# A change to a kernel

A Trainium2 kernel in raw Bass. Each change is traced through the code before it is run; then its result is given, and at the end why.

## The inputs

From the reference program:

~~~python
kernel_name = 'mk_flamingo_gated_d1_seqx_r8_f01f62'
~~~

The reference program's inputs, by name, type and shape:

~~~text
x: float32 [4, 256, 256]
fside_BxS2xS2_0: float32 [4, 256, 256]
ctx_1024: float32 [4, 256, 128]
g_xattn: float32 [1]
g_ffn: float32 [1]
L0_ffn_expert_wealth: float32 [8]
L0_ffn_conf_W: float32 [8, 256]
L0_ffn_conf_b: float32 [8]
L0_ffn_base_gate: float32 [256, 896]
L0_ffn_base_up: float32 [256, 896]
L0_ffn_base_down: float32 [896, 256]
L0_ffn_gate_A: float32 [8, 256, 64]
L0_ffn_gate_B: float32 [8, 64, 896]
L0_ffn_up_A: float32 [8, 256, 64]
L0_ffn_up_B: float32 [8, 64, 896]
L0_ffn_down_A: float32 [8, 896, 64]
L0_ffn_down_B: float32 [8, 64, 256]
~~~

## The kernel

This version passes the check below. Parts that the changes do not touch are left out, as marked.

~~~python
from contextlib import ExitStack
import concourse.bass as bass
from concourse import mybir
ALU = mybir.AluOpType
ACT = mybir.ActivationFunctionType
F32 = mybir.dt.float32
F32R = mybir.dt.float32r
I32 = mybir.dt.int32
U32 = mybir.dt.uint32
BF16 = mybir.dt.bfloat16
AX_X = mybir.AxisListType.X
P = 128
# ... lines 13 to 16 left out
BIG = 3.0e38
GE = 2
def pair_tiles(pairs, groups):
    return (pairs + groups * (P - 1)) // P
def products_of(m):
    def split_product(outs, hi, lo, whi, wlo, first, last):
        n = len(outs)
        for i in range(n):
            m.matmul(outs[i], hi, whi[i], start=first, stop=False, skip_group_check=True)
        for i in range(n):
            m.matmul(outs[i], hi, wlo[i], start=False, stop=False, skip_group_check=True)
        for i in range(n):
            ins = m.matmul(outs[i], lo, whi[i], start=False, stop=last, skip_group_check=True)
        return ins
    return split_product
def build(nc, x, fside, ctxw, g_xattn, g_ffn, wealth, conf_W, conf_b,
          base_gate, base_up, base_down, gate_A, gate_B, up_A, up_B, down_A, down_B, xn, gun, yg, out):
    NB, S, H = x.shape
    I2 = ctxw.shape[2]
    E, _, R = gate_A.shape
    I = base_gate.shape[1]
    ER = E * R
    SCALING = 16.0 / 64.0
    TB = S // P
    NT = NB * TB
    HC, EC, IC = H // P, ER // P, I // P
    IH = I // 2
    K = 2
    NG = K * NT
    PAIRS = NG * P
    G = E // GE
    GR = GE * R
    PT = pair_tiles(PAIRS, G)
# ... lines 50 to 53 left out
    with stack:
        def sem(name):
            return stack.enter_context(nc.semaphore(name))
        def sb(name, shape, dt=F32, scope=stack):
            return scope.enter_context(nc.sbuf_tensor(name, shape, dt))
        def ps(name, shape, dt=F32, scope=stack):
            return scope.enter_context(nc.psum_tensor(name, shape, dt))
        xs_all = sb("x_resid", [P, NT, H])
        ident = sb("ident", [P, P])
        identb = sb("identb", [P, P], BF16)
        stage1 = ExitStack()
# ... lines 65 to 71 stand in the diff
        WBg_lo = sb("WBg_lo", [P, G, I], F32R)
        WB_hi, WB_lo = (WBg_hi, WBu_hi), (WBg_lo, WBu_lo)
        WA_hi = sb("WA_hi", [P, HC, 2, G, GR], F32R)
        WA_lo = sb("WA_lo", [P, HC, 2, G, GR], F32R)
        WdA_hi = sb("WdA_hi", [P, IC, G, GR], F32R)
        WdA_lo = sb("WdA_lo", [P, IC, G, GR], F32R)
# ... lines 78 to 81 left out
        gid = sb("gid", [1, PT], I32)
        dest = sb("dest", [P, PT], I32)
        tok = sb("tok", [P, PT], I32)
        mask = sb("mask", [P, PT, GE])
# ... lines 86 to 92 left out
        with part1:
            def s1(name, shape, dt=F32):
                return sb(name, shape, dt, part1)
# ... lines 96 to 116 left out
            spread2 = s1("spread2", [P, NT])
            rstd2 = s1("rstd2", [P, NT])
            cW = s1("cW", [E, H])
            cWT_hi = s1("cWT_hi", [P, HC, E], F32R)
            cWT_lo = s1("cWT_lo", [P, HC, E], F32R)
            rows = s1("rows", [P, 2, E])
# ... lines 123 to 132 stand in the diff
            onesb = s1("onesb", [P, P], BF16)
            place = s1("place", [P, NG, G])
            placef = s1("placef", [P, NG])
# ... lines 136 to 143 stand in the diff
            fcol = s1("fcol", [P, P])
# ... lines 145 to 157 stand in the diff
            with linear:
                qT = sb("qT", [P, NB, 2, HC, S], BF16, linear)
            linear = ExitStack()
            with linear:
                atrow = sb("atrow", [P, NG, P], BF16, linear)
            sb("qT_rows", [P, NB, 2, HC, S], BF16, part1)
            x2T_hi = s1("x2T_hi", [P, NB, HC, S], F32R)
            x2T_lo = s1("x2T_lo", [P, NB, HC, S], F32R)
# ... lines 166 to 194 left out
        with psum:
            A = [ps(f"bank{i}", [P, 512], F32, psum) for i in range(8)]
# ... lines 197 to 202 left out
            pX = ps("pX", [P, 512], F32, psum)
        d_c, d_small = sem("d_c"), sem("d_small")
        d_x, d_w = [sem(f"d_x{b}") for b in range(NB)], [sem(f"d_w{b}") for b in range(NB)]
        d_xn = sem("d_xn")
# ... lines 207 to 217 left out
        s_t2, s_t2T, s_q2T, s_mm2, s_cbc, s_crow = sem("s_t2"), sem("s_t2T"), sem("s_q2T"), sem("s_mm2"), sem("s_cbc"), sem("s_crow")
        s_deq2, s_x1 = sem("s_deq2"), sem("s_x1")
        s_bg, s_bu, s_bgc, s_buc = sem("s_bg"), sem("s_bu"), sem("s_bgc"), sem("s_buc")
# ... lines 221 to 227 stand in the diff
        s_before0 = sem("s_before0")
        s_pickb, s_rank, s_atrow, s_attrib, s_sorted, s_plan = (sem("s_pickb"), sem("s_rank"), sem("s_atrow"), sem("s_attrib"),
                                                               sem("s_sorted"), sem("s_plan"))
        d_xin, d_y = sem("d_xin"), sem("d_y")
        d_bin = [sem("d_bin0"), sem("d_bin1")]
        s_gadd, s_uadd = sem("s_gadd"), sem("s_uadd")
        s_direct = sem("s_direct")
        s_xT, s_xhi, s_xlo = sem("s_xT"), sem("s_xhi"), sem("s_xlo")
        s_A, s_xac, s_xaT, s_xahi, s_xalo = sem("s_A"), sem("s_xac"), sem("s_xaT"), sem("s_xahi"), sem("s_xalo")
# ... lines 237 to 247 left out
        def add(moves, hi, lo, width):
# ... lines 249 to 270 left out
        CH_U = len(chunks)
# ... lines 272 to 274 left out
        CH_1 = len(chunks)
# ... lines 276 to 281 left out
        NCH = len(chunks)
# ... lines 283 to 285 left out
        PRE = NT - 2
# ... lines 287 to 293 left out
        def beta(b):
            return A[2 * b + 1]
# ... lines 296 to 303 left out
        def _(sp):
# ... lines 305 to 319 left out
            for b in range(NB):
                sp.wait_ge(s_sum[b], 1)
                sp.dma_start(ov[b], xs_all[:, TB * b:TB * (b + 1), :]).then_inc(d_out, 16)
            sp.wait_ge(d_out, 16 * NB)
        @block.gpsimd
        def _(pool):
            g = nc.gpsimd
            g.memset(ident[:, :], 0.0).then_inc(s_zero, 1)
            g.memset(ones[:, :], 1.0).then_inc(s_ones, 1)
            pool.wait_ge(s_zero, 1)
            g.affine_select(out=ident[:, :], in_=ident[:, :], compare_op=ALU.not_equal, fill=1.0, base=0,
                            pattern=[[-1, P]], channel_multiplier=1).then_inc(s_ident, 1)
            pool.wait_ge(s_ident, 1)
            g.tensor_copy(identb[:, :], ident[:, :]).then_inc(s_identb, 1)
            g.memset(before[:, :], 1.0).then_inc(s_before0, 1)
            pool.wait_ge(s_before0, 1)
            g.affine_select(out=before[:, :], in_=before[:, :], compare_op=ALU.is_ge, fill=0.0, base=-1,
                            pattern=[[1, P]], channel_multiplier=-1).then_inc(s_before, 1)
# ... lines 338 to 345 left out
            for i, value in enumerate((-0.5, 0.5)):
                g.memset(half[:, i, :], value).then_inc(s_half, 1)
            for e in range(E):
# ... lines 349 to 355 stand in the diff
                if n >= CH_1:
                    src = src.rearrange("p (c h) -> p c h", h=H)
                pool.wait_ge(s_whi, n + 1)
                g.tensor_tensor(lo, src, hi, ALU.subtract).then_inc(s_wlo, 1)
            lo_done = [0]
            def lo(count):
                for _ in range(count):
                    split_lo(lo_done[0])
                    lo_done[0] += 1
            def deviations(b, wide, made, root, rooted):
                ts = slice(TB * b, TB * (b + 1))
                pool.wait_ge(made, b + 1)
                g.tensor_tensor(root[:, ts], wide[:, ts], half[:, 0, 0:TB], ALU.pow).then_inc(rooted, 1)
# ... lines 369 to 372 left out
            def roots1(b):
                pool.wait_ge(s_ratio, b + 1)
                g.tensor_tensor(s_rs[:, b], tmp8[:, b, :].unsqueeze(1).to_broadcast([P, 2, HC]), half[:, :, :], ALU.pow).then_inc(s_srs, 1)
            def gated(b):
                pool.wait_ge(s_sg, b + 1)
                hq = dequantised(b)
                g.tensor_tensor(q2[:, b, 0:2, :], hq[:, :, 0:I2], hq[:, :, I2:2 * I2], ALU.mult).then_inc(s_a, 1)
            def roots2(b):
                pool.wait_ge(s_ratio2, b + 1)
                g.tensor_tensor(s_rs2[:, b], tmp4[:, b:b + 1].to_broadcast([P, 2]), half[:, :, 0], ALU.pow).then_inc(s_srs2, 1)
# ... lines 383 to 406 left out
            lo(1)
            gated(3)
            deviations2(1)
            lo(1)
            roots2(3)
            lo(4)
# ... lines 413 to 419 stand in the diff
                g.indirect_dma_start(out=xin[:, :], out_offset=None, in_=xn,
                                     in_offset=bass.IndirectOffsetOnAxis(ap=tok[:, j:j + 1], axis=0)).then_inc(d_xin, 16)
            def gather_base(j):
# ... lines 423 to 425 left out
                g.indirect_dma_start(out=bin_[:, j % 2].rearrange("p a i -> p (a i)"), out_offset=None, in_=gun,
                                     in_offset=bass.IndirectOffsetOnAxis(ap=tok[:, j:j + 1], axis=0)).then_inc(d_bin[j % 2], 16)
            def scatter(j):
                pool.wait_ge(s_yc, j + 1)
                g.indirect_dma_start(out=yg, out_offset=bass.IndirectOffsetOnAxis(ap=dest[:, j:j + 1], axis=0),
# ... lines 431 to 453 stand in the diff
                bt = slice(TB * b, TB * (b + 1))
                g.tensor_tensor(xs_all[:, bt, :], xs_all[:, bt, :], yr[:, 1, bt, :], ALU.add).then_inc(s_sum[b], 1)
        @block.scalar
        def _(act):
# ... lines 458 to 461 left out
            a.dma_start(cW[:, :], conf_W).then_inc(d_small, 16)
            a.dma_start(rows[:, 0, :], conf_b.rearrange("(a e) -> a e", a=1).to_broadcast([P, E])).then_inc(d_small, 16)
            a.dma_start(rows[:, 1, :], wealth.rearrange("(a e) -> a e", a=1).to_broadcast([P, E])).then_inc(d_small, 16)
            a.dma_start(gin[:, 0:1], g_xattn.rearrange("(a e) -> a e", a=1).to_broadcast([P, 1])).then_inc(d_small, 16)
            a.dma_start(gin[:, 1:2], g_ffn.rearrange("(a e) -> a e", a=1).to_broadcast([P, 1])).then_inc(d_small, 16)
            def split(count, end=CH_1):
                for _ in range(count):
# ... lines 469 to 471 left out
                    _, hi, _, width = chunks[n]
                    src = raw[:, n % RING, 0:width]
                    if n >= CH_1:
# ... lines 475 to 481 stand in the diff
            done = [0]
            def rows_scaled(b):
# ... lines 484 to 495 left out
            def integers_w(b):
                act.wait_ge(s_twT, b + 1)
                a.activation(qT[:, b, 1].rearrange("p c s -> p (c s)"), beta(b)[:, :], ACT.Identity, bias=rounder[:, 1:2]).then_inc(s_qw, 1)
            def scales_w(b):
                act.wait_ge(s_wbc, b + 1)
                a.copy(row_scales(b), beta(b)[:, 0:S]).then_inc(s_wrow, 1)
# ... lines 502 to 513 left out
            def scales_c(b):
                act.wait_ge(s_cbc, b + 1)
                a.copy(row_scales(b), alpha(b)[:, 0:S]).then_inc(s_crow, 1)
            def x2_hi(b):
# ... lines 518 to 526 stand in the diff
                base_store(t)
            def base_half(t, gu):
                made, copied = ((s_bg, s_bgc), (s_bu, s_buc))[gu]
                act.wait_ge(made, t + 1)
                if t >= 2 and gu == 0:
                    act.wait_ge(d_bn[t % 2], 16 * (t // 2))
                a.copy(brow[:, t % 2, gu].rearrange("p (a i) -> p a i", a=2), base_bank(t, gu)[:, :, 0:IH]).then_inc(copied, 1)
            def base_store(t):
                act.wait_ge(s_bgc, t + 1)
                act.wait_ge(s_buc, t + 1)
                a.dma_start(gun[t * P:(t + 1) * P, :], brow[:, t % 2].rearrange("p a i -> p (a i)")).then_inc(d_bn[t % 2], 16)
# ... lines 538 to 550 left out
            act.wait_ge(d_small, 80)
# ... lines 552 to 575 left out
            split(1)
            scales_w(3)
            x2_hi(0)
# ... lines 579 to 585 stand in the diff
            integers2(2)
            split(1)
# ... lines 588 to 594 stand in the diff
            base_half(1, 0)
            scales_c(3)
            split(1)
            base_half(1, 1)
            base_store(1)
# ... lines 600 to 624 stand in the diff
            split(2)
            base_half(5, 0)
# ... lines 627 to 638 stand in the diff
                    act.wait_ge(s_A, j)
                if isinstance(j, int) and j == 1:
                    act.wait_ge(s_direct, 1)
                a.copy(xT_hi[:, :, :].rearrange("p c q -> p (c q)"), pX[:, 0:H]).then_inc(s_xhi, 1)
            def xa_hi(j, first=False):
                act.wait_ge(s_xaT, j + 1)
                if not first:
                    act.wait_ge(s_u, j)
                a.copy(xaT_hi[:, :, :].rearrange("p a q -> p (a q)"), pX[:, H:H + 2 * P]).then_inc(s_xahi, 1)
            def group(j):
                src = gid[0:1, j:j + 1] if isinstance(j, int) else gid[0:1, bass.ds(j, 1)]
                return act.value_load(src, min_val=0, max_val=G - 1)
            def down_A_group(j, i, g):
                if isinstance(j, int) and j == 0:
                    act.wait_ge(s_wlo, CH_DA)
                else:
                    act.wait_ge(s_down, j)
                to, w = ((Wd_hi, WdA_hi), (Wd_lo, WdA_lo))[i]
                a.copy(to[:, :, H:H + GR], w[:, :, bass.ds(g, 1), :].rearrange("p c a r -> p c (a r)")).then_inc(s_Wd, 1)
            def silu(j):
                act.wait_ge(s_gadd, j + 1)
                a.activation(gb[:, :], gb[:, :], ACT.Silu).then_inc(s_silu, 1)
            def h_hi(j, first=False):
                act.wait_ge(s_hT, j + 1)
                if not first:
                    act.wait_ge(s_down, j)
                a.copy(hT_hi[:, :, :].rearrange("p c q -> p (c q)"),
                       pT[:, :, :].rearrange("p a q -> p (a q)")[:, 0:I]).then_inc(s_hhi, 1)
            def z_hi(j, first=False):
# ... lines 668 to 670 left out
                a.copy(zT_hi[:, :], pX[:, 0:P]).then_inc(s_zhi, 1)
            def tile(j, back2=True, back3=True, last=False):
# ... lines 673 to 676 left out
                down_A_group(j - 1, 0, g)
                down_A_group(j - 1, 1, g)
                if not last:
                    x_hi(j + 1)
# ... lines 681 to 696 stand in the diff
            tile(PT - 1, last=True)
            g = group(PT - 1)
            h_hi(PT - 1)
            z_hi(PT - 2)
            down_A_group(PT - 1, 0, g)
# ... lines 702 to 709 left out
        def _(dve):
# ... lines 711 to 713 left out
            def link(ins):
                ins.then_inc(s_chain, 1)
                chains[0] += 1
                dve.wait_ge(s_chain, chains[0])
# ... lines 718 to 793 left out
            def smooth2(b):
# ... lines 795 to 797 left out
                v.tensor_tensor(q2v, q2v, beta(b)[:, 0:2 * I2].rearrange("p (w q) -> p w q", w=2).unsqueeze(2).to_broadcast([P, 2, 2, I2]),
                                ALU.mult).then_inc(s_smooth2, 1)
# ... lines 800 to 806 left out
                v.tensor_scalar(sc2g[:, b, :], am[:, 0:TB], EPS, step[:, :], ALU.max, ALU.mult).then_inc(s_sc2g, 1)
# ... lines 808 to 815 left out
            def residual(b):
                dve.wait_ge(s_deq2, b + 1)
                xv_ = xs_all[:, 2 * b:2 * b + 2, :]
                v.tensor_tensor(xv_, xv_, dequantised(b), ALU.add).then_inc(s_x1, 1)
            def x2_lo(b):
# ... lines 821 to 831 stand in the diff
            stats1(1)
            normal1(0)
# ... lines 834 to 867 left out
            residual(1)
            dequantise1(3)
# ... lines 870 to 879 stand in the diff
            dequantise2(3)
            normal2(2)
            residual(3)
# ... lines 883 to 934 stand in the diff
            v.tensor_tensor(atrow[:, :, :], prow[:, :].unsqueeze(2).to_broadcast([P, NG, P]),
# ... lines 936 to 961 stand in the diff
            dve.wait_ge(s_share, 3)
            dve.wait_ge(d_xn, 16 * NB)
            def x_lo(j):
                dve.wait_ge(s_xhi, j + 1)
                v.tensor_tensor(xT_lo[:, :, :].rearrange("p c q -> p (c q)"), pX[:, 0:H],
                                xT_hi[:, :, :].rearrange("p c q -> p (c q)"), ALU.subtract).then_inc(s_xlo, 1)
# ... lines 968 to 972 left out
            def xa_mask(j, first=False):
                dve.wait_ge(s_A, j + 1)
                if not first:
                    dve.wait_ge(s_xaT, j)
                v.tensor_tensor(xa[:, :, :, :], pX[:, H:2 * H].rearrange("p (a e r) -> p a e r", a=2, e=GE), mask_of(j, 2),
                                ALU.mult).then_inc(s_xac, 1)
            def z_mask(j, first=False):
                dve.wait_ge(s_down, j + 1)
                if not first:
                    dve.wait_ge(s_zT, j)
                v.tensor_tensor(zb[:, :, :], pY[:, H:H + GR].rearrange("p (e r) -> p e r", e=GE), mask_of(j, 1),
                                ALU.mult).then_inc(s_zc, 1)
            def xa_lo(j):
                dve.wait_ge(s_xahi, j + 1)
                v.tensor_tensor(xaT_lo[:, :, :].rearrange("p a q -> p (a q)"), pX[:, H:H + 2 * P],
                                xaT_hi[:, :, :].rearrange("p a q -> p (a q)"), ALU.subtract).then_inc(s_xalo, 1)
            def halves(ap):
                return ap.rearrange("p (a i) -> p a i", a=2)
            def g_add(j, slot, first=False):
                dve.wait_ge(s_g, j + 1)
                if first:
                    v.tensor_copy(halves(gb[:, :]), pG[:, :, 0:IH]).then_inc(s_gadd, 1)
                    return
                dve.wait_ge(d_bin[slot], 8 * j + (0, 8)[slot])
                dve.wait_ge(s_h, j)
                v.tensor_tensor(halves(gb[:, :]), pG[:, :, 0:IH], halves(bin_[:, slot, 0, :]), ALU.add).then_inc(s_gadd, 1)
            def u_add(j, slot, first=False):
                dve.wait_ge(s_u, j + 1)
                if first:
                    v.tensor_copy(halves(hbuf[:, :]), pU[:, :, 0:IH]).then_inc(s_uadd, 1)
                    return
                dve.wait_ge(s_hT, j)
                v.tensor_tensor(halves(hbuf[:, :]), pU[:, :, 0:IH], halves(bin_[:, slot, 1, :]), ALU.add).then_inc(s_uadd, 1)
            def h_mul(j):
                dve.wait_ge(s_silu, j + 1)
                dve.wait_ge(s_uadd, j + 1)
                v.tensor_tensor(hbuf[:, :], hbuf[:, :], gb[:, :], ALU.mult).then_inc(s_h, 1)
            def h_lo(j):
                dve.wait_ge(s_hhi, j + 1)
                v.tensor_tensor(hT_lo[:, :, :].rearrange("p c q -> p (c q)"),
                                pT[:, :, :].rearrange("p a q -> p (a q)")[:, 0:I],
                                hT_hi[:, :, :].rearrange("p c q -> p (c q)"), ALU.subtract).then_inc(s_hlo, 1)
# ... lines 1015 to 1040 left out
            x_lo(1)
            for i in range(2):
                dve.wait_ge(d_bn[i], 16 * NT // 2)
            g_add(0, 0, True)
            xa_mask(1)
# ... lines 1046 to 1052 stand in the diff
                tile(j, 0)
                tile(j + 1, 1)
            tile(PT - 1, (PT - 1) % 2, last=True)
            z_lo(PT - 2)
            h_lo(PT - 1)
# ... lines 1058 to 1061 left out
            for b in range(NB):
                dve.wait_ge(d_rows[b][0], 16)
                for t in range(TB * b, TB * (b + 1)):
                    v.scalar_tensor_tensor(out=xs_all[:, t, :], in0=yr[:, 0, t, :], scalar=share[:, 0, t:t + 1],
                                           in1=xs_all[:, t, :], op0=ALU.mult, op1=ALU.add).then_inc(s_out1, 1)
# ... lines 1067 to 1074 left out
        def _(pe):
# ... lines 1076 to 1154 left out
            def logit_weights_T():
                pe.wait_ge(d_small, 80)
                pe.wait_ge(s_deq2, 1)
                for c in range(HC):
                    ins = m.transpose(beta(0)[:, c * E:(c + 1) * E], cW[:, c * P:(c + 1) * P], ident[0:E, 0:E])
                ins.then_inc(s_cWTp, 1)
            split_product = products_of(m)
            def logits(b):
                pe.wait_ge(s_x2lo, b + 1)
# ... lines 1164 to 1172 stand in the diff
                                     [Wbase_hi[:, gu, c, i * IH:(i + 1) * IH] for i in range(2)],
                                     [Wbase_lo[:, gu, c, i * IH:(i + 1) * IH] for i in range(2)], c == 0, last)
            def base_half(t, gu):
# ... lines 1176 to 1182 stand in the diff
                        pe.wait_ge(s_buc, t)
                elif gu == 0:
                    if t == TB:
                        pe.wait_ge(s_buc, t)
# ... lines 1187 to 1193 stand in the diff
                for c in range(HC):
                    if t == 0:
                        pe.wait_ge(s_wlo, 2 * (gu * HC + c + 1))
                    ins = base_product(base_bank(t, gu), gu, c, x2T_hi[:, b, c, q], x2T_lo[:, b, c, q], c == HC - 1)
                ins.then_inc(made, 1)
            def base(t):
                base_half(t, 0)
                base_half(t, 1)
# ... lines 1202 to 1261 left out
            base_half(1, 1)
            x2_T(2)
            base_half(2, 0)
            logits(2)
# ... lines 1266 to 1277 stand in the diff
            pe.wait_ge(s_before, 2)
            pe.wait_ge(s_onesb, 1)
            CNT = NG * G
            pf = pickb[:, :, :].rearrange("p g e -> p (g e)")
            m.matmul(A[7][:, 0:CNT], beforeb[:, :], pf, start=True, stop=True)
            for d in range(1, NG):
                m.matmul(A[7][:, d * G:CNT], onesb[:, :], pf[:, 0:CNT - d * G], start=False, stop=True, skip_group_check=True)
            for g in range(NG):
# ... lines 1286 to 1302 stand in the diff
            def x_T(j):
                pe.wait_ge(d_xin, 16 * (j + 1))
                for c in range(HC):
                    ins = m.transpose(pX[:, c * P:(c + 1) * P], xin[:, c * P:(c + 1) * P], ident[:, :])
                ins.then_inc(s_xT, 1)
            def project_A(j, e):
                pe.wait_ge(s_xlo, j + 1)
                for c in range(HC):
                    wsl = [w[:, c, :, bass.ds(e, 1), :].rearrange("p a g r -> p a (g r)") for w in (WA_hi, WA_lo)]
                    ins = split_product([pX[:, H:2 * H].rearrange("p (a r) -> p a r", a=2)], xT_hi[:, c, :], xT_lo[:, c, :],
                                        [wsl[0]], [wsl[1]], c == 0, c == HC - 1)
                ins.then_inc(s_A, 1)
            def xa_T(j):
                pe.wait_ge(s_xac, j + 1)
                for gu in range(2):
                    ins = m.transpose(pX[:, H + gu * P:H + (gu + 1) * P], xa[:, gu].rearrange("p e r -> p (e r)"), ident[:, :])
                ins.then_inc(s_xaT, 1)
            def expand_B(j, gu, halves_, e, first=False):
                if halves_[0] == 0:
                    if gu == 0:
                        pe.wait_ge(s_xalo, j + 1)
# ... lines 1324 to 1333 left out
            def h_T(j, first=False):
                pe.wait_ge(s_h, j + 1)
                if not first:
                    pe.wait_ge(s_hlo, j)
                for c in range(IC):
                    ins = m.transpose(pT[:, c // 4, (c % 4) * P:(c % 4 + 1) * P], hbuf[:, c * P:(c + 1) * P], ident[:, :])
                ins.then_inc(s_hT, 1)
            def down_products(j, chunks_, first=False):
# ... lines 1342 to 1357 left out
            def down_B_products(j, e):
                pe.wait_ge(s_zlo, j + 1)
                wsl = [w[:, bass.ds(e, 1), :].rearrange("p a w -> p (a w)") for w in (WdB_hi, WdB_lo)]
                split_product([pY[:, 0:H]], zT_hi[:, :], zT_lo[:, :], [wsl[0]], [wsl[1]], False, True).then_inc(s_y, 1)
            def tile(j, back2=True, last=False):
# ... lines 1363 to 1379 left out
                down_products(j - 1, range(IC - 1, IC), not back2)
                h_T(j)
            def direct(gu):
                pe.wait_ge((s_bgc, s_buc)[gu], NT)
                for c in range(HC):
# ... lines 1385 to 1404 stand in the diff
                tile(j)
                tile(j + 1)
            tile(PT - 1, last=True)
            z_T(PT - 2)
            down_B_products(PT - 2, group(PT - 2))
# ... lines 1410 to 1429 left out
    for name, rows, cols in (("normed", tokens, shape[2]), ("base_products", tokens, 2 * inputs['L0_ffn_base_gate'].shape[1]),
                             ("results", pairs + 128 * tiles, shape[2])):
# ... lines 1432 to 1436 left out
~~~

## The check

Each version is built for the chip and then run in the instruction-level simulator with its race detector on. The run must end, and the outputs must be finite and agree with the reference within bounds. A version can fail by a data race, a semaphore race, a deadlock, NaN or inf, wrong values, a read of memory that it has not written, or a refusal by the build. The simulator fills memory that was never written with NaN and refuses most reads of bytes that still belong to an earlier tile.

## Change 1, to the kernel above

~~~diff
--- before.py
+++ after.py
@@ -65,7 +65,6 @@
         with stage1:
             q1 = sb("q1", [P, 4, NB, H], F32, stage1)
             q2 = sb("q2", [P, NB, 4, I2], F32, stage1)
-            confT = sb("confT", [E, NB, S], F32, stage1)
         WBu_hi = sb("WBu_hi", [P, G, I], F32R)
         WBu_lo = sb("WBu_lo", [P, G, I], F32R)
         WBg_hi = sb("WBg_hi", [P, G, I], F32R)
@@ -123,10 +122,10 @@
             gin = s1("gin", [P, 2])
             rounder = s1("rounder", [P, 2])
             bids = s1("bids", [P, NT, E])
-            eq = s1("eq", [P, NT, E])
             pick = s1("pick", [P, K, NT, E])
             pickb = s1("pickb", [P, NG, G], BF16)
-            gp = s1("gp", [P, NG, G])
+            code = s1("code", [P, NG])
+            gnum = s1("gnum", [P, NG])
             par = s1("par", [P, NG])
             before = s1("before", [P, P])
             beforeb = s1("beforeb", [P, P], BF16)
@@ -136,8 +135,6 @@
             ptile = s1("ptile", [P, NG])
             prow = s1("prow", [P, NG])
             csum = s1("csum", [P, 3, 2 * G])
-            tiles_g = s1("tiles_g", [P, G])
-            start_g = s1("start_g", [P, G])
             icol = s1("icol", [P, P], I32)
             irow = s1("irow", [P, 1], I32)
             ipad = s1("ipad", [P, PT], I32)
@@ -145,13 +142,14 @@
             frow = s1("frow", [P, 1])
             fpad = s1("fpad", [P, PT])
             attile = s1("attile", [P, NG, PT])
-            attrib = s1("attrib", [P, NG, 4, PT], BF16)
-            sorted_ = s1("sorted", [P, 4, PT])
+            attrib = s1("attrib", [P, NG, 2, PT], BF16)
+            sorted_ = s1("sorted", [P, 2, PT])
+            second_e = s1("second_e", [P, PT])
+            empty = s1("empty", [P, PT])
             destf = s1("destf", [P, PT])
             past = s1("past", [1, PT, G])
             gidf = s1("gidf", [1, PT])
             best = s1("best", [P, 2, NT])
-            key = s1("key", [P, NT])
             tiebreak = s1("tiebreak", [P, E])
             dif = s1("dif", [P, NT])
             linear = ExitStack()
@@ -221,7 +219,7 @@
         d_bn = [sem("d_bn0"), sem("d_bn1")]
         s_var2, s_rstd2, s_x2 = sem("s_var2"), sem("s_rstd2"), sem("s_x2")
         s_x2Tp, s_x2hi, s_x2lo, s_cWTp, s_cWT = sem("s_x2Tp"), sem("s_x2hi"), sem("s_x2lo"), sem("s_cWTp"), sem("s_cWT")
-        s_confT, s_confTc, s_conf = sem("s_confT"), sem("s_confTc"), sem("s_conf")
+        s_confT, s_gid = sem("s_confT"), sem("s_gid")
         s_logit, s_sig, s_dif, s_share = sem("s_logit"), sem("s_sig"), sem("s_dif"), sem("s_share")
         s_zero, s_warm, s_rounder, s_half, s_eps = sem("s_zero"), sem("s_warm"), sem("s_rounder"), sem("s_half"), sem("s_eps")
         s_before, s_onesb, s_iota = sem("s_before"), sem("s_onesb"), sem("s_iota")
@@ -349,7 +347,7 @@
                 g.memset(tiebreak[:, e:e + 1], float(E - e)).then_inc(s_tiebreak, 1)
             g.iota(icol[:, :], pattern=[[1, P]], base=0, channel_multiplier=0).then_inc(s_iota, 1)
             g.iota(irow[:, :], pattern=[[1, 1]], base=0, channel_multiplier=1).then_inc(s_iota, 1)
-            g.iota(ipad[:, :], pattern=[[P, PT]], base=PAIRS, channel_multiplier=1).then_inc(s_iota, 1)
+            g.iota(ipad[:, :], pattern=[[P, PT]], base=PAIRS + P, channel_multiplier=1).then_inc(s_iota, 1)
             def split_lo(n):
                 _, hi, lo, width = chunks[n]
                 src = raw[:, n % RING, 0:width]
@@ -413,7 +411,7 @@
             deviations2(2)
             lo(1)
             deviations2(3)
-            lo(CH_1 - lo_done[0])
+            lo(CH_U - lo_done[0])
             def gather(j):
                 if j:
                     pool.wait_ge(s_xT, j)
@@ -431,23 +429,24 @@
                                      in_=yb[:, :], in_offset=None).then_inc(d_y, 16)
             pool.wait_ge(s_plan, 1)
             pool.wait_ge(d_xn, 16 * NB)
-            pool.wait_ge(s_share, 3)
             gather(0)
+            lo(5)
             gather(1)
+            lo(CH_1 - lo_done[0])
+            pool.wait_ge(s_buc, NT)
+            for n in range(CH_1, NCH):
+                split_lo(n)
+            gather(2)
             for i in range(2):
                 pool.wait_ge(d_bn[i], 16 * NT // 2)
             pool.wait_ge(s_direct, 1)
             gather_base(1)
             gather_base(2)
-            for n in range(CH_1, NCH):
-                split_lo(n)
-            for j in range(1, PT + 3):
-                if 2 <= j < PT:
+            for j in range(3, PT + 3):
+                if j < PT:
                     gather(j)
-                if 3 <= j < PT:
                     gather_base(j)
-                if j >= 3:
-                    scatter(j - 3)
+                scatter(j - 3)
             for b in range(0, NB, 2):
                 pool.wait_ge(s_out1, TB * (b + 1))
                 pool.wait_ge(s_second, b // 2 + 1)
@@ -475,7 +474,7 @@
                         src = src.rearrange("p (c h) -> p c h", h=H)
                     if n == CH_U:
                         act.wait_ge(d_xn, 16 * NB)
-                        act.wait_ge(s_conf, 1)
+                        act.wait_ge(s_logit, NB)
                     act.wait_ge(d_raw[n % RING], landed[n])
                     a.copy(hi, src).then_inc(s_whi, 1)
                     done[0] += 1
@@ -518,9 +517,6 @@
                 act.wait_ge(s_x2Tp, b + 1)
                 a.dma_start(xn[b * S:(b + 1) * S, :].rearrange("(t p) h -> p t h", p=P), q1[:, 0:2, b, :]).then_inc(d_xn, 16)
                 a.copy(x2T_hi[:, b].rearrange("p c s -> p (c s)"), alpha(b)[:, :]).then_inc(s_x2hi, 1)
-            def conf_rows(b):
-                act.wait_ge(s_confT, b + 1)
-                a.copy(confT[:, b, :], beta(b)[0:E, 0:S]).then_inc(s_confTc, 1)
             def base_out(t):
                 for gu in range(2):
                     base_half(t, gu)
@@ -579,7 +575,6 @@
             split(1)
             silu1(3)
             split(2)
-            conf_rows(0)
             scaled2(2)
             base_half(0, 0)
             x2_hi(1)
@@ -588,7 +583,6 @@
             scaled2(3)
             base_half(0, 1)
             base_store(0)
-            conf_rows(1)
             scales_c(2)
             integers2(3)
             split(1)
@@ -600,25 +594,23 @@
             split(1)
             x2_hi(2)
             base_half(2, 0)
-            conf_rows(2)
             x2_hi(3)
             a.activation(warm[:, :], gates[:, 0:1], ACT.Sigmoid).then_inc(s_warm, 1)
             base_half(2, 1)
             base_store(2)
-            conf_rows(3)
             split(1)
-            act.wait_ge(s_logit, 1)
-            a.activation(bids[:, :, :], bids[:, :, :], ACT.Sigmoid).then_inc(s_sig, 1)
+            act.wait_ge(s_logit, NB)
+            a.activation(A[4][:, 0:NT * E], bids[:, :, :].rearrange("p t e -> p (t e)"), ACT.Sigmoid).then_inc(s_sig, 1)
             split(2)
             base_half(3, 0)
             split(1)
             base_half(3, 1)
             base_store(3)
-            split(2)
-            base_half(4, 0)
             act.wait_ge(s_dif, 1)
             a.activation(share[:, 0, :], dif[:, :], ACT.Sigmoid).then_inc(s_share, 1)
             a.activation(share[:, 1, :], dif[:, :], ACT.Sigmoid, scale=-1.0).then_inc(s_share, 1)
+            split(1)
+            base_half(4, 0)
             split(2)
             base_half(4, 1)
             base_store(4)
@@ -627,12 +619,6 @@
             split(2)
             base_half(5, 1)
             base_store(5)
-            split(CH_1)
-            for t in range(PRE, NT):
-                base_out(t)
-            act.wait_ge(s_plan, 1)
-            act.wait_ge(d_xn, 16 * NB)
-            act.wait_ge(s_share, 3)
             def x_hi(j):
                 act.wait_ge(s_xT, j + 1)
                 if not (isinstance(j, int) and j == 0):
@@ -681,16 +667,30 @@
                 silu(j)
                 if not last:
                     xa_hi(j + 1)
+            base_half(6, 0)
+            act.wait_ge(s_plan, 1)
+            act.wait_ge(d_xn, 16 * NB)
             x_hi(0)
+            split(CH_1)
+            base_half(6, 1)
+            base_store(6)
+            base_half(7, 0)
             xa_hi(0, first=True)
+            base_half(7, 1)
+            base_store(7)
             a.activation(warm[:, :], gates[:, 0:1], ACT.Silu).then_inc(s_warm, 1)
+            split(NCH - CH_1, NCH)
+            act.wait_ge(s_gid, 1)
+            g = group(0)
+            down_A_group(0, 0, g)
+            down_A_group(0, 1, g)
             x_hi(1)
-            for i in range(2):
-                act.wait_ge(d_bn[i], 16 * NT // 2)
-            split(NCH - CH_1, NCH)
             silu(0)
             xa_hi(1)
-            tile(1, back2=False)
+            x_hi(2)
+            h_hi(0, True)
+            silu(1)
+            xa_hi(2)
             tile(2, back3=False)
             with act.Fori(3, PT - 1) as j:
                 tile(j)
@@ -821,11 +821,23 @@
                 dve.wait_ge(s_x2hi, b + 1)
                 v.tensor_tensor(x2T_lo[:, b].rearrange("p c s -> p (c s)"), alpha(b)[:, :],
                                 x2T_hi[:, b].rearrange("p c s -> p (c s)"), ALU.subtract).then_inc(s_x2lo, 1)
+            def logits_in(b):
+                dve.wait_ge(s_confT, b + 1)
+                if b == 0:
+                    dve.wait_ge(d_small, 80)
+                v.tensor_tensor(bids[:, TB * b:TB * (b + 1), :], beta(b)[:, 0:TB * E].rearrange("p (t e) -> p t e", t=TB),
+                                rows[:, 0, :].unsqueeze(1).to_broadcast([P, TB, E]), ALU.add).then_inc(s_logit, 1)
             def logit_weights():
                 dve.wait_ge(s_cWTp, 1)
                 pc = beta(0)[:, 0:HC * E].rearrange("p (c e) -> p c e", c=HC)
                 link(v.tensor_copy(cWT_hi[:, :, :], pc))
                 v.tensor_tensor(cWT_lo[:, :, :], pc, cWT_hi[:, :, :], ALU.subtract).then_inc(s_cWT, 1)
+            dve.wait_ge(s_iota, 3)
+            v.tensor_copy(fcol[:, :], icol[:, :])
+            v.tensor_copy(frow[:, :], irow[:, :])
+            v.tensor_copy(fpad[:, :], ipad[:, :])
+            link(v.memset(csum[:, :, :], 0.0))
+            link(v.tensor_scalar(gnum[:, :], fcol[:, 0:NG], 1.0, None, ALU.add))
             dve.wait_ge(s_eps, 3)
             stats1(0)
             weights_amax(0)
@@ -870,10 +882,12 @@
             stats2(1)
             x2_lo(0)
             normal2(1)
+            logits_in(0)
             smooth2(2)
             gated_amax(3)
             smooth2(3)
             x2_lo(1)
+            logits_in(1)
             dequantise2(2)
             residual(2)
             stats2(2)
@@ -883,52 +897,45 @@
             stats2(3)
             x2_lo(2)
             normal2(3)
+            logits_in(2)
             x2_lo(3)
-            def row(r):
-                return rows[:, r, :].unsqueeze(1).to_broadcast([P, NT, E])
+            logits_in(3)
+            bid = A[4][:, 0:NT * E].rearrange("p (t e) -> p t e", t=NT)
+            eq = A[4][:, NT * E:2 * NT * E].rearrange("p (t e) -> p t e", t=NT)
+            key = A[4][:, 2 * NT * E:2 * NT * E + NT]
             def per_tile(ap):
                 return ap.unsqueeze(2).to_broadcast([P, NT, E])
-            dve.wait_ge(s_conf, 1)
-            dve.wait_ge(d_small, 80)
-            v.tensor_tensor(bids[:, :, :], A[4][:, 0:NT * E].rearrange("p (t e) -> p t e", t=NT), row(0), ALU.add).then_inc(s_logit, 1)
             dve.wait_ge(s_sig, 1)
             dve.wait_ge(s_tiebreak, E)
             tiebreak_b = tiebreak[:, :].unsqueeze(1).to_broadcast([P, NT, E])
-            link(v.tensor_tensor(bids[:, :, :], bids[:, :, :], row(1), ALU.mult))
+            link(v.tensor_tensor(bid, bid, rows[:, 1, :].unsqueeze(1).to_broadcast([P, NT, E]), ALU.mult))
             for k in range(K):
-                link(v.tensor_reduce(best[:, k, :], bids[:, :, :], AX_X, ALU.max))
-                link(v.tensor_tensor(eq[:, :, :], bids[:, :, :], per_tile(best[:, k, :]), ALU.is_equal))
-                link(v.tensor_tensor(eq[:, :, :], eq[:, :, :], tiebreak_b, ALU.mult))
-                link(v.tensor_reduce(key[:, :], eq[:, :, :], AX_X, ALU.max))
-                link(v.tensor_tensor(pick[:, k], tiebreak_b, per_tile(key[:, :]), ALU.is_equal))
+                link(v.tensor_reduce(best[:, k, :], bid, AX_X, ALU.max))
+                link(v.tensor_tensor(eq, bid, per_tile(best[:, k, :]), ALU.is_equal))
+                link(v.tensor_tensor(eq, eq, tiebreak_b, ALU.mult))
+                link(v.tensor_reduce(key, eq, AX_X, ALU.max))
+                link(v.tensor_tensor(pick[:, k], tiebreak_b, per_tile(key), ALU.is_equal))
                 if k == 0:
-                    link(v.scalar_tensor_tensor(out=bids[:, :, :], in0=pick[:, k], scalar=-BIG, in1=bids[:, :, :],
-                                                op0=ALU.mult, op1=ALU.add))
-                else:
-                    v.tensor_tensor(dif[:, :], best[:, 0, :], best[:, 1, :], ALU.subtract).then_inc(s_dif, 1)
+                    link(v.scalar_tensor_tensor(out=bid, in0=pick[:, k], scalar=-BIG, in1=bid, op0=ALU.mult, op1=ALU.add))
             pick_ = pick[:, :, :, :].rearrange("p k t (g a) -> p (k t) g a", a=GE)
-            link(v.tensor_reduce(gp[:, :, :], pick_, AX_X, ALU.add))
-            v.tensor_copy(pickb[:, :, :], gp[:, :, :]).then_inc(s_pickb, 1)
-            v.tensor_reduce(par[:, :], pick_[:, :, :, 1], AX_X, ALU.add)
-            dve.wait_ge(s_iota, 3)
-            v.tensor_copy(fcol[:, :], icol[:, :])
-            v.tensor_copy(frow[:, :], irow[:, :])
-            v.tensor_copy(fpad[:, :], ipad[:, :])
-            link(v.memset(csum[:, :, :], 0.0))
+            v.tensor_reduce(pickb[:, :, :], pick_, AX_X, ALU.max).then_inc(s_pickb, 1)
+            v.tensor_tensor(dif[:, :], best[:, 0, :], best[:, 1, :], ALU.subtract).then_inc(s_dif, 1)
+            link(v.tensor_reduce(par[:, :], pick_[:, :, :, 1], AX_X, ALU.add))
+            link(v.scalar_tensor_tensor(out=code[:, :], in0=par[:, :], scalar=float(NG), in1=gnum[:, :], op0=ALU.mult, op1=ALU.add))
             dve.wait_ge(s_rank, 1)
+            dve.wait_ge(s_pickb, 1)
             CNT = NG * G
             def floor_of(out_, in_, plus):
                 link(v.tensor_scalar(out_, in_, 1.0 / P, plus - 0.5 + 0.5 / P, ALU.mult, ALU.add))
                 link(v.tensor_scalar(out_, out_, ROUND, ROUND, ALU.add, ALU.subtract))
-            floor_of(tiles_g[:, :], A[7][:, CNT:CNT + G], 1.0 - 1.0 / P)
-            link(v.tensor_copy(csum[:, 0, G:2 * G], tiles_g[:, :]))
+            floor_of(csum[:, 0, G:2 * G], A[7][:, CNT:CNT + G], 1.0 - 1.0 / P)
             for i, d in enumerate((1, 2)):
                 link(v.tensor_tensor(csum[:, i + 1, G:2 * G], csum[:, i, G:2 * G], csum[:, i, G - d:2 * G - d], ALU.add))
             ends = csum[:, 2, G:2 * G]
-            link(v.tensor_tensor(start_g[:, :], ends, tiles_g[:, :], ALU.subtract))
-            link(v.scalar_tensor_tensor(out=place[:, :, :], in0=start_g[:, :].unsqueeze(1).to_broadcast([P, NG, G]), scalar=float(P),
+            starts = csum[:, 2, G - 1:2 * G - 1]
+            link(v.scalar_tensor_tensor(out=place[:, :, :], in0=starts.unsqueeze(1).to_broadcast([P, NG, G]), scalar=float(P),
                                         in1=A[7][:, 0:CNT].rearrange("p (g e) -> p g e", g=NG), op0=ALU.mult, op1=ALU.add))
-            link(v.tensor_tensor(place[:, :, :], place[:, :, :], gp[:, :, :], ALU.mult))
+            link(v.tensor_tensor(place[:, :, :], place[:, :, :], pickb[:, :, :], ALU.mult))
             link(v.tensor_reduce(placef[:, :], place[:, :, :], AX_X, ALU.add))
             floor_of(ptile[:, :], placef[:, :], 0.0)
             link(v.scalar_tensor_tensor(out=prow[:, :], in0=ptile[:, :], scalar=-float(P), in1=placef[:, :], op0=ALU.mult, op1=ALU.add))
@@ -936,26 +943,26 @@
                             fcol[:, :].unsqueeze(1).to_broadcast([P, NG, P]), ALU.is_equal).then_inc(s_atrow, 1)
             link(v.tensor_tensor(attile[:, :, :], ptile[:, :].unsqueeze(2).to_broadcast([P, NG, PT]),
                                  fcol[:, 0:PT].unsqueeze(1).to_broadcast([P, NG, PT]), ALU.is_equal))
-            v.tensor_tensor(attrib[:, :, 0, :], attile[:, :, :], fcol[:, 0:NG].unsqueeze(2).to_broadcast([P, NG, PT]), ALU.mult)
-            v.tensor_scalar(attrib[:, :, 1, :], attile[:, :, :], frow[:, :], None, ALU.mult)
-            v.tensor_tensor(attrib[:, :, 2, :], attile[:, :, :], par[:, :].unsqueeze(2).to_broadcast([P, NG, PT]), ALU.mult)
-            v.tensor_copy(attrib[:, :, 3, :], attile[:, :, :]).then_inc(s_attrib, 1)
+            v.tensor_tensor(attrib[:, :, 0, :], attile[:, :, :], code[:, :].unsqueeze(2).to_broadcast([P, NG, PT]), ALU.mult)
+            v.tensor_scalar(attrib[:, :, 1, :], attile[:, :, :], frow[:, :], None, ALU.mult).then_inc(s_attrib, 1)
+            dve.wait_ge(s_sorted, 1)
+            link(v.tensor_copy(sorted_[:, :, :], A[6][:, 0:2 * PT].rearrange("p (a j) -> p a j", a=2)))
+            link(v.tensor_scalar(second_e[:, :], sorted_[:, 0, :], float(NG) + 0.5, None, ALU.is_gt))
+            link(v.scalar_tensor_tensor(out=destf[:, :], in0=sorted_[:, 0, :], scalar=float(P), in1=sorted_[:, 1, :],
+                                        op0=ALU.mult, op1=ALU.add))
+            link(v.scalar_tensor_tensor(out=destf[:, :], in0=second_e[:, :], scalar=-float(P * NG), in1=destf[:, :],
+                                        op0=ALU.mult, op1=ALU.add))
+            link(v.scalar_tensor_tensor(out=empty[:, :], in0=sorted_[:, 0, :], scalar=0.5, in1=fpad[:, :], op0=ALU.is_lt, op1=ALU.mult))
+            link(v.tensor_tensor(destf[:, :], destf[:, :], empty[:, :], ALU.add))
+            link(v.tensor_scalar(dest[:, :], destf[:, :], -float(P), None, ALU.add))
+            v.tensor_scalar(tok[:, :], dest[:, :], NT * P - 1, None, ALU.bitwise_and).then_inc(s_plan, 1)
             link(v.tensor_tensor(past[:, :, :], fcol[0:1, 0:PT].unsqueeze(2).to_broadcast([1, PT, G]),
                                  ends[0:1].unsqueeze(1).to_broadcast([1, PT, G]), ALU.is_ge))
             link(v.tensor_reduce(gidf[:, :], past[:, :, :], AX_X, ALU.add))
             link(v.tensor_scalar(gidf[:, :], gidf[:, :], float(G - 1), None, ALU.min))
-            v.tensor_copy(gid[:, :], gidf[:, :])
-            dve.wait_ge(s_sorted, 1)
-            link(v.tensor_copy(sorted_[:, :, :], A[6][:, 0:4 * PT].rearrange("p (a j) -> p a j", a=4)))
-            v.tensor_scalar(mask[:, :, 1], sorted_[:, 2, :], SCALING, None, ALU.mult)
-            v.tensor_scalar(mask[:, :, 0], sorted_[:, 2, :], -SCALING, SCALING, ALU.mult, ALU.add)
-            link(v.scalar_tensor_tensor(out=destf[:, :], in0=sorted_[:, 0, :], scalar=float(P), in1=sorted_[:, 1, :],
-                                        op0=ALU.mult, op1=ALU.add))
-            link(v.tensor_tensor(sorted_[:, 3, :], sorted_[:, 3, :], fpad[:, :], ALU.mult))
-            link(v.tensor_tensor(destf[:, :], destf[:, :], fpad[:, :], ALU.add))
-            link(v.tensor_tensor(destf[:, :], destf[:, :], sorted_[:, 3, :], ALU.subtract))
-            link(v.tensor_copy(dest[:, :], destf[:, :]))
-            v.tensor_scalar(tok[:, :], dest[:, :], NT * P - 1, None, ALU.bitwise_and).then_inc(s_plan, 1)
+            v.tensor_copy(gid[:, :], gidf[:, :]).then_inc(s_gid, 1)
+            v.tensor_scalar(mask[:, :, 1], second_e[:, :], SCALING, None, ALU.mult)
+            v.tensor_scalar(mask[:, :, 0], second_e[:, :], -SCALING, SCALING, ALU.mult, ALU.add)
             dve.wait_ge(s_share, 2)
             v.tensor_scalar(share[:, :, :], share[:, :, :], gates[:, 1:2], None, ALU.mult).then_inc(s_share, 1)
             dve.wait_ge(s_plan, 1)
@@ -1046,7 +1053,14 @@
             u_add(0, 0, True)
             xa_lo(1)
             h_mul(0)
-            tile(1, 1, back2=False)
+            g_add(1, 1)
+            x_lo(2)
+            h_lo(0)
+            u_add(1, 1)
+            h_mul(1)
+            xa_mask(2)
+            xa_lo(2)
+            z_mask(0, True)
             tile(2, 0, back3=False)
             tile(3, 1)
             with dve.Fori(4, PT - 2, 2) as j:
@@ -1164,9 +1178,11 @@
                 pe.wait_ge(s_deq2, b + 1)
                 if b == 0:
                     pe.wait_ge(s_cWT, 1)
-                for c in range(HC):
-                    ins = split_product([beta(b)[0:E, 0:S]], cWT_hi[:, c, :], cWT_lo[:, c, :],
-                                        [x2T_hi[:, b, c, :]], [x2T_lo[:, b, c, :]], c == 0, c == HC - 1)
+                for j in range(TB):
+                    q = slice(j * P, (j + 1) * P)
+                    for c in range(HC):
+                        ins = split_product([beta(b)[:, j * E:(j + 1) * E]], x2T_hi[:, b, c, q], x2T_lo[:, b, c, q],
+                                            [cWT_hi[:, c, :]], [cWT_lo[:, c, :]], c == 0, c == HC - 1)
                 ins.then_inc(s_confT, 1)
             def base_product(pp, gu, c, x_hi, x_lo, last):
                 return split_product([pp[:, i, 0:IH] for i in range(2)], x_hi, x_lo,
@@ -1176,7 +1192,7 @@
                 b, q = t // TB, slice((t % TB) * P, (t % TB + 1) * P)
                 made = (s_bg, s_bu)[gu]
                 if t < TB:
-                    pe.wait_ge(s_confTc, 1)
+                    pe.wait_ge(s_logit, 1)
                     if gu:
                         pe.wait_ge(s_bgc, t + 1)
                     elif t:
@@ -1187,7 +1203,7 @@
                     pe.wait_ge(s_bgc, t)
                 else:
                     if t == TB:
-                        pe.wait_ge(s_confTc, 2)
+                        pe.wait_ge(s_logit, 2)
                     pe.wait_ge(s_buc, t)
                 if t % TB == 0 and gu == 0:
                     pe.wait_ge(s_x2lo, b + 1)
@@ -1266,12 +1282,6 @@
             x2_T(3)
             base_half(2, 1)
             logits(3)
-            pe.wait_ge(s_confTc, NB)
-            pe.wait_ge(s_x2lo, 3)
-            for t in range(NT):
-                q = (t % TB) * P
-                ins = m.transpose(A[4][:, t * E:(t + 1) * E], confT[:, t // TB, q:q + P], ident[0:E, 0:E])
-            ins.then_inc(s_conf, 1)
             base_half(3, 0)
             base_half(3, 1)
             pe.wait_ge(s_pickb, 1)
@@ -1286,17 +1296,14 @@
                 ins = m.matmul(A[7][:, CNT:CNT + G], onesb[:, :], pickb[:, g, :], start=False, stop=(g == NG - 1), skip_group_check=True)
             ins.then_inc(s_rank, 1)
             base(4)
-            base(5)
-            base_half(6, 0)
             pe.wait_ge(s_atrow, 1)
             pe.wait_ge(s_attrib, 1)
             for g in range(NG):
-                ins = m.matmul(A[6][:, 0:4 * PT], atrow[:, g, :], attrib[:, g].rearrange("p a j -> p (a j)"),
+                ins = m.matmul(A[6][:, 0:2 * PT], atrow[:, g, :], attrib[:, g].rearrange("p a j -> p (a j)"),
                                start=(g == 0), stop=(g == NG - 1))
             ins.then_inc(s_sorted, 1)
-            base_half(6, 1)
-            base(7)
-            pe.wait_ge(s_plan, 1)
+            base(5)
+            base_half(6, 0)
             def group(j):
                 src = gid[0:1, j:j + 1] if isinstance(j, int) else gid[0:1, bass.ds(j, 1)]
                 return pe.value_load(src, min_val=0, max_val=G - 1)
@@ -1385,20 +1392,32 @@
                     ins = base_product((pG, pU)[gu], gu, c, xT_hi[:, c, :], xT_lo[:, c, :], False)
                 return ins
             x_T(0)
+            base_half(6, 1)
+            pe.wait_ge(s_gid, 1)
             pe.wait_ge(s_wlo, CH_A)
             project_A(0, group(0))
+            base_half(7, 0)
+            x_T(1)
+            xa_T(0)
+            base_half(7, 1)
             direct(0)
-            xa_T(0)
             direct(1).then_inc(s_direct, 1)
-            pe.wait_ge(s_xalo, 1)
-            x_T(1)
             e = group(0)
             expand_B(0, 0, (0, 1), e, first=True)
             project_A(1, group(1))
             expand_B(0, 1, (0, 1), e, True)
             xa_T(1)
+            e = group(1)
+            expand_B(1, 0, (0, 1), e)
+            x_T(2)
+            expand_B(1, 1, (0, 1), e)
             h_T(0, True)
-            tile(1, back2=False)
+            down_products(0, range(0, 3), True)
+            project_A(2, group(2))
+            down_products(0, range(3, IC - 1), True)
+            xa_T(2)
+            down_products(0, range(IC - 1, IC), True)
+            h_T(1)
             tile(2)
             tile(3)
             with pe.Fori(4, PT - 2, 2) as j:
~~~

### Trace

1. Hunks in order.
 - Allocations: `confT` leaves `stage1`; `eq`, `gp`, `tiles_g`, `start_g`, `key` go; `code`, `gnum`, `second_e`, `empty` arrive; `attrib` and `sorted_` shrink from 4 to 2 rows.
 - Semaphores: `s_confTc`, `s_conf` go; `s_gid` arrives; `s_logit` now counts to NB.
 - Pool: `ipad` base plus P; the low-half split stops at `CH_U` before the gathers; `s_share` wait dropped; gathers 1 and 2 and the last splits move.
 - Scalar: `conf_rows` goes; the sigmoid goes into `A[4]`; base halves 6 and 7 mix with `x_hi(0)`, `xa_hi(0)`; tile 1 is unrolled.
 - Vector: `logits_in` added; routing works in bank 4 (`bid`, `eq`, `key`); new dest arithmetic; `gid` after `s_plan`.
 - Tensor: logits come out token-major; the confidence transposes go; `x_T(0)`, `project_A(0)`, `x_T(1)`, `xa_T(0)` mix with base 6 and 7; the wait `s_xalo, 1` before `x_T(1)` goes; tile 1 is unrolled.

2. Sizes. `pX` is 512 fp32 columns holding `[0:H]` and `[H:2H]`, so H = 256 and HC = 2. TB = 2, NB = 4, NT = 8, NG = 16. The two prefix steps in `csum` fit G = 4, E = 8. PAIRS = 2048 and PT = (2048 + 508)//128 = 19. Bank 4 then holds `bid` at 0:64, `eq` at 64:128, `key` at 128:136, within 512 columns.

3. Are the operands in bank 4 legal? The Trainium skill's PSUM page allows a VectorE instruction one tensor input from PSUM. `bid*rows`: one. `is_equal(bid, best)`: one. `eq*tiebreak`: one. `is_equal(tiebreak_b, key)`: one. The `scalar_tensor_tensor` reads `pick` (SBUF) and `bid`: one. All writes are fp32. That closes.

4. Is bank 4 free when the sigmoid writes it? `act.wait_ge(s_logit, NB)` needs `logits_in(3)`, which follows `x2_lo(2)` on the vector queue. The scalar engine's own `x2_hi(2)` is covered by the same wait, since `x2_lo(2)` waits `s_x2hi, 3`. Base waits for t ≥ TB name only earlier base copies and `s_logit, 2`, which fits banks 0 to 3, though `base_bank` is not printed. `bids` is written by four `logits_in` calls, all ahead of the wait, and the vector side takes `s_sig`.

5. Values. `code` = 16·par + g + 1, at most 32, exact in bf16; `frow` ≤ 127 is exact. For g = 3, par = 1, row 5: code 20, above 16.5, so dest = 2560 + 5 − 2048 − 128 = 389 = 3·128 + 5. Right. An empty slot: 0 + (2048 + 128 + …) − 128 = 2048 + …. Right. `starts = csum[:, 2, G-1:2G-1]` is the exclusive prefix, with a zero at index G−1 from the early memset. `pickb` by max equals the old sum, since the two picks are in different rows of `pick` and each is one-hot. The bf16 output comes from max, not an accumulating add.

6. Logits: per j, the first matmul has `start=True`, clearing bank `beta(b)` bits after group j−1 ended. The data of j = 0 stays. That closes. Waits on the removed `s_confTc` were all replaced by `s_logit`: `beta(0)` is free at 1, `beta(1)` at 2.

7. Is there a cycle at the start of the tile phase? Pool: `gather(0)`, `lo(5)`, `gather(1)` after `s_xT` 1. PE: `base_half(6, 0)`, `x_T(0)`, `base_half(6, 1)`, `s_gid`, `project_A(0)`. Scalar: base 6 gate, `x_hi(0)`, `split(CH_1)`, base 6 up, base 7 gate, `xa_hi(0)`, base 7 up. `xa_hi(0)` needs `xa_T(0)`, which PE issues before `base_half(7, 1)`. No cycle in the printed lines; split counts against `RING` are left out.

8. Now bank 7 (`pX`) over the same stretch. New PE lines:
 `project_A(0, group(0))`, `base_half(7, 0)`, `x_T(1)`, `xa_T(0)`.
 `project_A(0)` ends with `s_A` = 1. On the vector engine `xa_mask(0)` waits `s_A, 1` and reads `pX[:, H:2 * H]`. `x_T(1)` writes `pX[:, 0:256]`. `pX` is [P, 512] fp32 = 2 KiB, exactly one bank. Can the write meet the read?

9. The waits ahead of `x_T(1)`: its own is `d_xin, 16 * 2`, fed by `gather(1)`, which waits `s_xT, 1`, i.e. only `x_T(0)`. Pool work before `gather(1)` waits `s_whi` from the scalar splits. `base_half(7, 0)` waits `s_bgc, 7`, the copy of base 6 gate, which the scalar engine makes before `x_hi(0)`. `project_A(0)` waits `s_xlo, 1`, `s_gid` and `s_wlo`, none later than `s_A`. The first PE wait on `s_xac` is in `xa_T(0)`, after `x_T(1)`. So nothing puts `xa_mask(0)` before `x_T(1)`.

10. Is anything in the opposite direction? `xa_mask(0)` waits `s_A, 1` only, and its place is in lines left out; a mask waiting for `x_T(1)` is not implied by any printed line, and `x_lo(1)` comes after it in the printed order. The accesses are unordered.

11. Do disjoint columns save it? The PSUM page says a TensorE write with a VectorE access on one bank and quadrant collides even at disjoint columns, and that guarding must be by bank. In the version before, `xa_T(0)` (waiting `s_xac`) and `pe.wait_ge(s_xalo, 1)` both came before `x_T(1)`; both orders are lost here. Elsewhere the printed code keeps the bank discipline: `x_T(2)` follows `expand_B(1, 0)`, which waits `s_xalo, 2`. Base half 7 gives some time between the two accesses, but time is not an order.

12. Other places. Scalar `xa_hi(0)` and vector `xa_lo(0)` follow `xa_T(0)`, which follows `x_T(1)` on PE, so those do not meet it. The last splits no longer follow `s_direct` or the scalar `d_bn` waits: previously `x_hi(1)` waited `s_direct` ahead of `split(NCH - CH_1, NCH)`. Whether `Wd` overlays `Wbase` or `brow` is in left-out lines. Likewise `gather(0)` now runs while the vector engine still writes `past`, `gidf`; where `xin` lies is not printed. These are added possibilities of a race, none of deadlock.

13. Weighing. The arithmetic and operand rules hold. The fault met is the write of bank 7 by `x_T(1)` with no order against `xa_mask(0)`'s read of the same bank. The dropped `s_share`, `s_direct` and `d_bn` waits point to the same class. The forecast is a race report; a pass remains possible if the detector compares bytes or actual times only and the overlays are harmless.

Verdict before the run: it fails with a data race (chance of passing: 27 in 100).

### Result

The version failed with a data race.

~~~text
PsumBankConflict: PSUM bank conflict (core 0): PE WRITE(pX) and the earlier DVE READ(pX) both use PSUM bank 7, partitions 0-31, and nothing orders them: the earlier instruction is DVE instruction #227 and engine PE is only synchronized with DVE instructions through #226.
Prior Instruction I-1478 : DVE TensorTensor wait:S[s_A]>=1 out=[dt.float32@xa_set:[[256, 128], [1, 256]]] in=[dt.float32@pX_set+256:[[512, 128], [1, 256]], dt.float32@mask_set:[[38, 128], [0, 2], [1, 2], [0, 64]]] op=AluOpType.mult  update:S[s_xac]++1
Current Instruction I-2377 :  PE Matmult wait:S[d_xin]>=32 out=[dt.float32@pX_set:[[512, 128], [1, 128]]] in=[dt.float32@ident_set:[[128, 128], [1, 128]], dt.float32@xin_set:[[256, 128], [1, 128]]] start_tensor_calc=True stop_tensor_calc=True is_transpose=True tile_size=(128, 128) tile_position=(0, 0) 
~~~

## Trying a fix

Steps 8 to 11 found this: I-2377 is the first transpose of `x_T(1)`, waiting only `d_xin` >= 32. DVE #227, I-1478, is `xa_mask(0)`, waiting `s_A` >= 1. PE knows DVE only through #226. `x_T(1)` must wait for #227's increment of `s_xac`.

~~~diff
--- before.py
+++ after.py
@@ -1398,4 +1398,5 @@
             project_A(0, group(0))
             base_half(7, 0)
+            pe.wait_ge(s_xac, 1)
             x_T(1)
             xa_T(0)
~~~

The wait puts the mask's read before both transposes of `x_T(1)`. `xa_mask(0)` needs only `s_A` 1, raised earlier on PE, so no printed cycle arises. `xa_T(0)` needed the same count already. `xa_hi(0)` follows `xa_T(0)`, and `x_hi(1)` follows it on the scalar queue, so bank 7 stays ordered. The risk left is step 12: weight copies or gathers overlaying memory still in use, hidden in left-out lines. Chance of passing: 77 in 100.

The patched version failed with a data race.

~~~text
PsumBankConflict: PSUM bank conflict (core 0): Activation READ(pX) and the earlier DVE READ(pX) both use PSUM bank 7, partitions 0-31, and nothing orders them: the earlier instruction is DVE instruction #228 and engine Activation is only synchronized with DVE instructions through #227. Two engines may not access one 2048-byte PSUM bank within the same 32-partition quadrant at the same time, reads included and whether or not their bytes overlap (here partitions 0-127 on DVE and 0-127 on Activation): the bank is one single-ported RAM per partition and the hardware does not arbitrate. On trn2 the NEFF runs to completion and NRT reports TRAINIUM_NC_ERROR_TYPE_PSUM_COLLISION (NRT_EXEC_COMPLETED_WITH_ERR, code 1004), a colliding read can return corrupted data and a colliding Activation or DVE write is mostly dropped; measured for every pairing of a PE write, an Activation read or write and a DVE read or write in one block, clean across quadrants and across banks. Order the two with a semaphore wait, or put them on different banks. (neuron-cc's scheduler fences such pairs, in a pass concour
~~~

### A second try, on top of the first

The first patch was right but too short: PE's conflict with DVE #227 is gone, and its neighbour shows. The message is cut before its instruction texts; it sets an Activation read of `pX` against DVE #228, with Activation synchronized through #227. After `xa_mask(0)`, #227, the next DVE read of `pX` is likely `xa_lo(0)`, released by `xa_hi(0)`. The Activation read is then `x_hi(1)`: its waits, `s_xT` 2, `s_A` 1 and `s_direct` 1, all come from PE work that needs no `s_xalo`. The change removed `pe.wait_ge(s_xalo, 1)` before `x_T(1)`, which had ordered them. `x_hi(1)` must wait for `s_xalo` 1; restoring it before `x_T(1)` would undo the early transpose. `x_T(2)` follows `expand_B(1, 0)`, hence `s_xalo` 2, so `x_hi(2)` needs nothing.

~~~diff
--- before.py
+++ after.py
@@ -685,4 +685,5 @@
             down_A_group(0, 0, g)
             down_A_group(0, 1, g)
+            act.wait_ge(s_xalo, 1)
             x_hi(1)
             silu(0)
~~~

`xa_lo(0)` then ends before `x_hi(1)` reads bank 7. Its own need, `s_xahi` 1, is met earlier on the scalar queue, and `x_lo(1)` likely follows it on DVE, so no cycle is seen. Later, `xa_T(1)` waits `s_xac` 2, raised after `x_lo(1)`, and `xa_T(2)` waits `s_xac` 3. The last scalar splits stand before `x_hi(1)` and drew no report. Overlays behind left-out lines and the steady tiles remain the risk. Chance of passing: 83 in 100.

The patched version passed the check.

The run confirms that the two waits suffice (not run on a chip). Together they cure the fault, at the price that `x_hi(1)` waits for `xa_lo(0)`. The first forecast's "so bank 7 stays ordered" was false: nothing put `xa_lo(0)` before `x_hi(1)`. The second cause's "would undo the early transpose" is too strong: `x_T(1)` behind `xa_T(0)` and `s_xalo` could stay ahead of `direct(0)`. Taking #228 to be `xa_lo(0)` and the Activation read to be `x_hi(1)` rested on left-out lines and a cut message; the pass bears it out, since the added wait stands right before `x_hi(1)` and takes the count that `xa_lo(0)` raises.

## Why change 1 failed

The deciding rule is the Trainium skill's PSUM page: guard by bank and quadrant, even at disjoint columns, and between two reads by different engines as well. Before the change, `xa_T(0)` with its `s_xac` wait and then `pe.wait_ge(s_xalo, 1)` stood ahead of `x_T(1)`. The first covered the mask's read. The second covered `xa_hi(0)` and `xa_lo(0)`, and through `s_xT` it also held back `x_hi(1)`. On a chip an overlap would raise the collision error and could spoil the reads. `base_half(7, 0)` stands between `project_A(0)` and the transpose on PE, but it does not wait for the mask, so it orders nothing.

The trace in hindsight. The forecast was right, and for the first reported pair: steps 8 to 10 hold, and so does step 11 on that pair. Step 11 is false in "Elsewhere the printed code keeps the bank discipline": `x_hi(1)` and `xa_lo(0)` read bank 7 with no order between them. The step names the lost `s_xalo` order, but the trace does not follow it to this second pair; step 12 tests `xa_lo(0)` against `x_T(1)` alone.

Step 4 is false in "name only earlier base copies and `s_logit, 2`": `pe.wait_ge(s_x2lo, b + 1)` also stands there when `t % TB == 0 and gu == 0`. Step 6 is false in "were all replaced by `s_logit`": of three removed PE waits, those for 1 and 2 were replaced, while `pe.wait_ge(s_confTc, NB)` went with its transposes. Neither touches the finding.

In the message, the stride of 38 on `mask` and of 256 on `xin` confirm PT = 19 and H = 256. Step 13 is loose in calling the `s_direct` wait dropped: no wait on `s_direct` is deleted, and the last splits only come ahead of it, as step 12 says. Step 12's doubts rested on left-out lines; the patched version keeps those splits and gathers, and the simulator raised nothing there.

To carry over. When a TensorE write is moved earlier past other work on a shared PSUM bank, list each VectorE or ScalarE access, read or write, of the same bank and quadrant, any columns, that must come before it, and find what orders that access ahead of the write. Then do the same for the accesses that the write releases, against reads and writes by the other engine.
